# A change to a kernel

A Trainium2 kernel in raw Bass. Each change is traced through the code before it is run; then its result is given, and at the end why.

## The kernel

This version passes the check below. Parts that the changes do not touch are left out, as marked.

~~~python
import concourse.bass as bass
from concourse import mybir
from contextlib import ExitStack
def gated_block(nc, x, token_ids, ctx_w, g_xattn, g_ffn, gate_w, gate_b, val_w, val_b, out_w, out_b, out):
    f32, f16, bf16 = mybir.dt.float32, mybir.dt.float16, mybir.dt.bfloat16
    i32, u32 = mybir.dt.int32, mybir.dt.uint32
    ALU, ACT, AX = mybir.AluOpType, mybir.ActivationFunctionType, mybir.AxisListType
    P = 128
    B, S, D = x.shape
    N = B * S
    E = ctx_w.shape[0]
    H = gate_w.shape[0]
    KD = D // P
    TILES = N // P
    UNITS = TILES + E - 1
    COLS = N // P
    PER_EXPERT = 25000 // E
    HC = H // D
    G = H // P
    EPS = 1e-5
    MAGIC = 12582912.0
    H_SCALE, W_SCALE, GU_SCALE = 64.0, 256.0, 4.0
    QMAX = 127.0
    CEIL = MAGIC * P
    OFF = 2 * N
    XG, XT = 5, 4
    MEAN, RSTD, TOKEN, ROW = D, D + 1, D + 2, D + 3
    EARLY = 2
    BEFORE_EARLY = UNITS - 3
    W_SLOT = 8
    GAMMA_SLOT = (4, 8, 12)
    PAIRS = 3 * G // 2
    x_rows = x.rearrange("b s d -> (b s) d")
    out_rows = out.rearrange("b s d -> (b s) d")
    tok_v = token_ids.rearrange("b (q c) -> (b q) c", c=COLS)
    x1_rows = nc.dram_tensor("x1_rows", (N, ROW), f32, kind="Internal").ap()
    ctx = ExitStack()
    with ctx:
        def sb(name, shape, dt):
            return ctx.enter_context(nc.sbuf_tensor(name, shape, dt))
        def sem(name):
            return ctx.enter_context(nc.semaphore(name))
        raw = sb("raw", [P, 3 * G, D], f32)
        raw_flat = raw[:, :, :].rearrange("p g d -> p (g d)")
        tern = sb("tern", [P, 3 * G, D], bf16)
        w_hi = sb("w_hi", [P, E * KD, D], f16)
        w_lo = sb("w_lo", [P, E * KD, D], f16)
        xg = sb("xg", [P, XG, D], f32)
        h_sb = sb("h_sb", [P, D], f32)
        gu_sb = sb("gu_sb", [P, D], f32)
        turned = sb("turned", [P, 4, D], f16)
        hT_hi, hT_lo, guT_hi, guT_lo = (turned[:, i, :] for i in range(4))
        x1_sb = sb("x1_sb", [P, 2, ROW], f32)
        sign_sb = sb("sign_sb", [P, 2, 2 * D], bf16)
        ident32 = sb("ident32", [P, P], f32)
        ident16 = sb("ident16", [P, P], bf16)
        ones32 = sb("ones32", [P, P], f32)
        ones16 = sb("ones16", [P, P], bf16)
        before16 = sb("before16", [P, P], bf16)
        mask = sb("mask", [P, COLS + 1, E], bf16)
        tok = sb("tok", [P, COLS], i32)
        gather_at = sb("gather_at", [P, UNITS], u32)
        scatter_at = sb("scatter_at", [P, UNITS], u32)
        expert_row = sb("expert_row", [1, UNITS], i32)
        mean_var = sb("mean_var", [P, 2], f32)
        rstd = sb("rstd", [P, 1], f32)
        bn6 = sb("bn6", [P, 2, 6], f32)
        halves = sb("halves", [P, 2], f32)
        magic = sb("magic", [P, 2], f32)
        gates = sb("gates", [P, 2], f32)
        tanh_g = sb("tanh_g", [P, 2], f32)
        y_scale = sb("y_scale", [P, 1], f32)
        abs_sum = sb("abs_sum", [P, PAIRS], f32)
        gam = sb("gam", [P, 3], f32)
        inv_gam = sb("inv_gam", [P, 3], f32)
# ... lines 76 to 79 left out
        def flat_pair(buffer, p):
            return buffer[:, 2 * p:2 * p + 2, :].rearrange("p a b -> p (a b)").bitcast(f32)
# ... lines 82 to 106 left out
        def area(n, dt=f32):
            v = raw_flat[:, at[0]:at[0] + n]
            at[0] += n
            return v if dt == f32 else v.bitcast(dt)
# ... lines 111 to 113 left out
        v_pre = area(2 * D).rearrange("p (b d) -> p b d", b=2)
        x1_in = area(XT * ROW).rearrange("p (b d) -> p b d", b=XT)
        xn = area(D)
        xq = area(D)
# ... lines 118 to 129 left out
        bank = [ctx.enter_context(nc.psum_tensor(f"bank{i}", [P, D], f32)) for i in range(8)]
        hT_ps, a_ps, guT_ps, y_ps = bank[0:4]
        wT_ps = [bank[4][:, :].bitcast(bf16), bank[5][:, :].bitcast(bf16)]
        small = bank[6]
# ... lines 134 to 138 left out
        pool_groups = (9, 11, 13, 15)
        w_full = {n: flat_pair(tern, PAIRS - len(pool_groups) + i) for i, n in enumerate(pool_groups)}
        g_ps, v_ps = bank[0:2], bank[2:4]
        ziT_ps = wT_ps
        xiT_ps = bank[6][:, :].bitcast(bf16)[:, 0:D]
        o_ps = bank[7]
        tok_loaded, gates_loaded = sem("tok_loaded"), sem("gates_loaded")
        ctx_loaded = [sem(f"ctx_loaded{e}") for e in range(E)]
        raw_loaded = [sem(f"raw_loaded{n}") for n in range(12)]
        consts_made, consts32, consts16 = sem("consts_made"), sem("consts32"), sem("consts16")
        mask_made, prefix_done, hot_made, perm_done = sem("mask_made"), sem("prefix_done"), sem("hot_made"), sem("perm_done")
        route_step, gather_ready, scatter_ready, experts_ready = (
            sem("route_step"), sem("gather_ready"), sem("scatter_ready"), sem("experts_ready"))
        row_loaded, named = [sem(f"row_loaded{n}") for n in range(XT)], sem("named")
        w_full_made, wlo_pool = sem("w_full_made"), sem("wlo_pool")
        unit_hot_made, silu_first = sem("unit_hot_made"), sem("silu_first")
        ctxT_done, whi_made, wlo_made = sem("ctxT_done"), sem("whi_made"), sem("wlo_made")
        tanh_made, yscale_made = sem("tanh_made"), sem("yscale_made")
        gathered = [sem(f"gathered{n}") for n in range(XG)]
        scattered = [sem(f"scattered{n}") for n in range(2)]
        rstd_made = sem("rstd_made")
        unit_bn, unit_aggr, x1_bn, x1_stats, eps_added, x1_ready = (
            sem("unit_bn"), sem("unit_aggr"), sem("x1_bn"), sem("x1_stats"), sem("eps_added"), sem("x1_ready"))
        h_made, hT_done, hThi_made, hTlo_made = sem("h_made"), sem("hT_done"), sem("hThi_made"), sem("hTlo_made")
        a_done, silu_made, gu_made = sem("a_done"), sem("silu_made"), sem("gu_made")
        guT_done, guThi_made, guTlo_made = sem("guT_done"), sem("guThi_made"), sem("guTlo_made")
        y_done, x1_made = sem("y_done"), sem("x1_made")
        abs_summed, gam_done, gam_step, gam_made = sem("abs_summed"), sem("gam_done"), sem("gam_step"), sem("gam_made")
        rounded, signed, wT_done, wT_kept = sem("rounded"), sem("signed"), sem("wT_done"), sem("wT_kept")
        bias_loaded = sem("bias_loaded")
        x1_loaded = [sem(f"x1_loaded{n}") for n in range(XT)]
        xn_made, x_step, xs_made, xq_made, xi_made, xiT_done, xiT_kept = (
            sem("xn_made"), sem("x_step"), sem("xs_made"), sem("xq_made"), sem("xi_made"), sem("xiT_done"), sem("xiT_kept"))
        g_done, v_done, g_made, v_made, s_made, z_made = (
            sem("g_done"), sem("v_done"), sem("g_made"), sem("v_made"), sem("s_made"), sem("z_made"))
        zmax_made, z_step, zs_made, zq_made, zi_made, ziT_done, ziT_kept = (
            sem("zmax_made"), sem("z_step"), sem("zs_made"), *([sem(f"{name}{half}") for half in range(2)] for name in (
                "zq_made", "zi_made", "ziT_done", "ziT_kept")))
        xs2_made, zs2_made, outgam_made = sem("xs2_made"), sem("zs2_made"), sem("outgam_made")
        o_done, o_made, biased, stored = sem("o_done"), sem("o_made"), sem("biased"), [sem("stored0"), sem("stored1")]
        def group_read(engine, n):
            if n in pool_groups:
                engine.wait_ge(w_full_made, pool_groups.index(n) + 1)
            else:
                engine.wait_ge(wlo_made, n + 1 - sum(g < n for g in pool_groups))
        block = ctx.enter_context(nc.Block())
        def flat(ap):
            return ap.rearrange("p a b -> p (a b)")
        @block.sync
        def _(sp):
            sp.dma_start(tok[:, :], tok_v).then_inc(tok_loaded, 16)
            for e in range(E):
                sp.dma_start(raw[:, 2 * G + KD * e:2 * G + KD * (e + 1), :],
                             ctx_w[e, :, :].rearrange("(c p) d -> p c d", p=P)).then_inc(ctx_loaded[e], 16)
            sp.dma_start(gates[:, 0:1], g_xattn.partition_broadcast(P)).then_inc(gates_loaded, 16)
            sp.dma_start(gates[:, 1:2], g_ffn.partition_broadcast(P)).then_inc(gates_loaded, 16)
            for q in range(XG):
                sp.wait_ge(gathered[q], 16)
            for n in range(12):
                if n >= XG:
                    sp.wait_ge(gathered[n % XG], 16 * (n // XG + 1))
                m, q = n // 4, n % 4
                if m < 2:
                    w = (gate_w, val_w)[m]
                    rows = w[q * 4 * P:(q + 1) * 4 * P, :].rearrange("(g p) d -> p g d", p=P)
                    sp.dma_start(raw[:, m * G + 4 * q:m * G + 4 * q + 4, :], rows).then_inc(raw_loaded[n], 16)
                else:
                    if q == 0:
                        sp.wait_ge(ctxT_done, E * KD)
                    for k in range(KD):
                        cols = out_w[k * P:(k + 1) * P, q * 4 * P:(q + 1) * 4 * P].rearrange("p (g m) -> p g m", m=P)
                        sp.dma_start(raw[:, 2 * G + 4 * q:2 * G + 4 * q + 4, k * P:(k + 1) * P], cols).then_inc(raw_loaded[n], 16)
            sp.wait_ge(signed, G)
            sp.dma_start(bias_g, gate_b.partition_broadcast(P)).then_inc(bias_loaded, 16)
            sp.dma_start(bias_v, val_b.partition_broadcast(P)).then_inc(bias_loaded, 16)
            sp.dma_start(bias_o, out_b.partition_broadcast(P)).then_inc(bias_loaded, 16)
            def stored_units(count):
                for n in range(2):
                    sp.wait_ge(scattered[n], 16 * ((count + 1 - n) // 2))
            def load_rows(t, n):
                sp.dma_start(x1_in[:, n, :], x1_rows[bass.ds(t * P, P), :]).then_inc(x1_loaded[n], 16)
            def load_tokens(t, n):
                sp.dma_start(row_at[:, n:n + 1], x1_rows[bass.ds(t * P, P), TOKEN:ROW],
                             allow_slow_non_contiguous=True).then_inc(row_loaded[n], 16)
            stored_units(BEFORE_EARLY)
            for t in range(EARLY):
                load_rows(t, t)
                load_tokens(t, t)
            stored_units(UNITS)
            for t in range(EARLY, XT):
                load_rows(t, t)
                load_tokens(t, t)
            with sp.Fori(0, TILES // XT - 1) as r:
                for n in range(XT):
                    t = r * XT + n
                    sp.wait_ge(o_made, t + 1)
                    load_rows(t + XT, n)
                    sp.wait_ge(stored[n % 2], 32 * r + 16 * (n // 2) + 16)
                    load_tokens(t + XT, n)
            for n in range(2):
                sp.wait_ge(stored[n], 16 * TILES // 2)
        @block.gpsimd
        def _(pool):
            nc.gpsimd.memset(one[:, :], 1.0).then_inc(consts32, 1)
            nc.gpsimd.memset(mask[:, COLS, :], 0.0).then_inc(consts16, 1)
            nc.gpsimd.memset(ones16[:, :], 1.0).then_inc(consts16, 1)
            nc.gpsimd.memset(before16[:, :], 1.0).then_inc(consts_made, 1)
            pool.wait_ge(consts_made, 1)
            nc.gpsimd.affine_select(out=before16[:, :], in_=before16[:, :], compare_op=ALU.is_gt, fill=0.0,
                                    base=0, pattern=[[1, P]], channel_multiplier=-1).then_inc(consts16, 1)
            nc.gpsimd.memset(ident32[:, :], 0.0).then_inc(consts_made, 1)
            pool.wait_ge(consts_made, 2)
            nc.gpsimd.affine_select(out=ident32[:, :], in_=ident32[:, :], compare_op=ALU.not_equal, fill=1.0,
                                    base=0, pattern=[[-1, P]], channel_multiplier=1).then_inc(consts_made, 1)
            for ap, pattern, first, step in ((iota_unit, [[P, UNITS]], 0, 0), (iota_id, [[1, COLS]], 1, COLS),
                                             (iota_place, [[P, UNITS]], 0, 1), (iota_col, [[1, P]], 0, 0)):
                nc.gpsimd.iota(ap, pattern=pattern, base=first, channel_multiplier=step,
                               allow_small_or_imprecise_dtypes=True).then_inc(consts32, 1)
            for ap, value in ((halves[:, 0:1], -0.5), (halves[:, 1:2], EPS),
                              (magic[:, 0:1], MAGIC), (magic[:, 1:2], -MAGIC), (ones32[:, :], 1.0)):
                nc.gpsimd.memset(ap, value).then_inc(consts32, 1)
            pool.wait_ge(consts_made, 3)
            nc.gpsimd.tensor_copy(ident16[:, :], ident32[:, :]).then_inc(consts16, 1)
            def gather(j):
                if j >= XG:
                    pool.wait_ge(x1_made, j - XG + 1)
                nc.gpsimd.indirect_dma_start(
                    out=xg[:, j % XG, :], out_offset=None, in_=x_rows,
                    in_offset=bass.IndirectOffsetOnAxis(ap=gather_at[:, j:j + 1], axis=0)).then_inc(gathered[j % XG], 16)
            def scatter(j):
                if j == 0:
                    pool.wait_ge(scatter_ready, 1)
                if j == BEFORE_EARLY:
                    for t in range(EARLY):
                        pool.wait_ge(x1_loaded[t], 16)
                        pool.wait_ge(row_loaded[t], 16)
                pool.wait_ge(named, j + 1)
                pool.wait_ge(x1_ready, j + 1)
                nc.gpsimd.indirect_dma_start(
                    out=x1_rows, out_offset=bass.IndirectOffsetOnAxis(ap=scatter_at[:, j:j + 1], axis=0),
                    in_=x1_sb[:, j % 2, :], in_offset=None, bounds_check=N - 1, oob_is_err=False,
                ).then_inc(scattered[j % 2], 16)
            eps_adds = [0]
            def rstd_of(var, to, kind, stats, n, made):
                pool.wait_ge(stats, n + 1)
                if n:
                    pool.wait_ge(made, n)
                eps = var_eps[:, kind:kind + 1]
                nc.gpsimd.tensor_tensor(eps, var, halves[:, 1:2], ALU.add).then_inc(eps_added, 1)
                eps_adds[0] += 1
                pool.wait_ge(eps_added, eps_adds[0])
                nc.gpsimd.tensor_tensor(to, eps, halves[:, 0:1], ALU.pow).then_inc(made, 1)
            def unit_rstd(j):
                rstd_of(mean_var[:, 1:2], rstd[:, :], 0, unit_aggr, j, rstd_made)
            def x1_rstd(j):
                column = x1_sb[:, j % 2, RSTD:RSTD + 1]
                rstd_of(column, column, 1, x1_stats, j, x1_ready)
                nc.gpsimd.tensor_copy(x1_sb[:, j % 2, TOKEN:ROW].bitcast(u32), gather_at[:, j:j + 1]).then_inc(named, 1)
            def round_pair(p):
                m = p // (G // 2)
                if p % (G // 2) == 0:
                    pool.wait_ge(gam_made, m + 1)
                    for q in range(4):
                        pool.wait_ge(raw_loaded[4 * m + q], 16 if m < 2 else 16 * KD)
                w = flat(raw[:, 2 * p:2 * p + 2, :])
                nc.gpsimd.tensor_scalar(w, w, inv_gam[:, m:m + 1], magic[:, 0:1], ALU.mult, ALU.add).then_inc(rounded, 1)
            pool.wait_ge(consts32, 10)
            pool.wait_ge(gather_ready, 1)
            for j in range(XG):
                gather(j)
            unit_rstd(0)
            for i, n in enumerate(pool_groups):
                pool.wait_ge(w_full_made, i + 1)
                pool.wait_ge(whi_made, n + 1)
                nc.gpsimd.tensor_tensor(w_lo[:, n, :], w_full[n], w_hi[:, n, :], ALU.subtract).then_inc(wlo_pool, 1)
            unit_rstd(1)
            for j in range(UNITS + 2):
                if j + 2 < UNITS:
                    unit_rstd(j + 2)
                if j >= 2:
                    x1_rstd(j - 2)
                    scatter(j - 2)
                if XG <= j + XG - 1 < UNITS:
                    gather(j + XG - 1)
                if W_SLOT <= j + 1 < W_SLOT + PAIRS // 2:
                    round_pair(2 * (j + 1 - W_SLOT))
                    round_pair(2 * (j + 1 - W_SLOT) + 1)
            def zi_free(u):
                for half in range(2):
                    pool.wait_ge(ziT_done[half], u)
            def unshift_z(u, half):
                pool.wait_ge(consts32, 10)
                pool.wait_ge(zq_made[half], u)
                a, b = half * H // 2, (half + 1) * H // 2
                nc.gpsimd.tensor_scalar(zi[:, a:b], zq[:, a:b], magic[:, 1:2], one[:, 0:1],
                                        ALU.add, ALU.mult).then_inc(zi_made[half], 1)
            def z_chunk(t, c):
                pool.wait_ge(s_made, HC * t + c + 1)
                pool.wait_ge(v_made, HC * t + c + 1)
                nc.gpsimd.tensor_tensor(flat(z[:, bass.ds(t % 2, 1), c * D:(c + 1) * D]), s_post[:, c % 2, :],
                                        v_pre[:, c % 2, :], ALU.mult).then_inc(z_made, 1)
            def add_bias(t):
                pool.wait_ge(xn_made, t + 1)
                v = flat(x1_in[:, bass.ds(t % XT, 1), 0:D])
                nc.gpsimd.tensor_tensor(v, v, bias_o, ALU.add).then_inc(biased, 1)
            def store(former, n):
                pool.wait_ge(consts32, 10)
                pool.wait_ge(o_made, former)
                nc.gpsimd.indirect_dma_start(
                    out=out_rows, out_offset=bass.IndirectOffsetOnAxis(ap=row_at[:, n:n + 1].bitcast(u32), axis=0),
                    in_=y_out[:, n % 2, :], in_offset=None).then_inc(stored[n % 2], 16)
            def slot(t, n, before=True, before2=True, after=True, unit=True, last=False):
                dynamic = not isinstance(t, int)
                t = pool.snap(t) if dynamic else t
                former = pool.snap(t - 1) if dynamic else t - 1
                if unit:
                    z_chunk(t, 0)
                if after and before:
                    add_bias(t + 1)
                if unit:
                    z_chunk(t, 1)
                if before2:
                    zi_free(former)
                if unit:
                    z_chunk(t, 2)
                if before:
                    unshift_z(t, 0)
                if unit and not last:
                    z_chunk(t, 3)
                if before and not last:
                    unshift_z(t, 1)
                if before2:
                    store(former, (n - 2) % XT)
# ... lines 372 to 387 left out
        def _(pe):
# ... lines 389 to 419 left out
            def turn_h(j):
                pe.wait_ge(h_made, j + 1)
                for k in range(KD):
                    last = nc.tensor.transpose(hT_ps[:, k * P:(k + 1) * P], h_sb[:, k * P:(k + 1) * P], ident32[:, :])
                last.then_inc(hT_done, 1)
            def expert_of(j):
                return pe.value_load(expert_row[0:1, bass.ds(j, 1)], min_val=0, max_val=(E - 1) * KD)
            def product(acc, hi, lo, e4, low_parts=False, between=None):
                for i, (a, w) in enumerate(((hi, w_hi), (lo, w_hi), (hi, w_lo))):
                    if i == 2 and low_parts:
                        pe.wait_ge(wlo_made, E * KD - len(pool_groups))
                        pe.wait_ge(wlo_pool, len(pool_groups))
                    if i == 1 and between is not None:
                        between()
                    for k in range(KD):
                        last = nc.tensor.matmul(acc[:, :], a[:, k * P:(k + 1) * P], flat(w[:, bass.ds(e4 + k, 1), :]),
                                                start=(k == 0 and i == 0), stop=(k == KD - 1 and i == 2))
                return last
            def turn_gu(j):
                pe.wait_ge(gu_made, j + 1)
                for k in range(KD):
                    last = nc.tensor.transpose(guT_ps[:, k * P:(k + 1) * P], gu_sb[:, k * P:(k + 1) * P], ident32[:, :])
                last.then_inc(guT_done, 1)
            def turn_pair(p, b, first=False):
                pe.wait_ge(signed, p + 1)
                if not first:
                    pe.wait_ge(wT_kept, p - 1)
                for i in range(2):
                    for k in range(KD):
                        c = i * D + k * P
                        last = nc.tensor.transpose(wT_ps[b][:, c:c + P], sign_sb[:, b, c:c + P], ident16[:, :])
                last.then_inc(wT_done, 1)
            def slot(j, before=True, unit=True, after=True, pairs=False, first_pairs=False, low_parts=False, first=None):
                if before:
                    turn_gu(j - 1)
                if unit:
                    e4 = expert_of(j) if first is None else first
                    pe.wait_ge(hTlo_made, j + 1)
                    product(a_ps, hT_hi, hT_lo, e4, low_parts).then_inc(a_done, 1)
                if after:
                    turn_h(j + 1)
                if pairs:
                    for b in range(2):
                        turn_pair(2 * (j - W_SLOT - 1) + b, b, first_pairs)
                if before:
                    e4 = expert_of(j - 1)
                    pe.wait_ge(guTlo_made, j)
                    if not (isinstance(j, int) and j == 1):
                        pe.wait_ge(x1_made, j - 1)
                    product(y_ps, guT_hi, guT_lo, e4).then_inc(y_done, 1)
            def sum_gamma(m):
                pe.wait_ge(abs_summed, G // 2 * (m + 1))
                pe.wait_ge(consts32, 10)
                if m:
                    pe.wait_ge(gam_made, m)
                of = slice(G // 2 * m, G // 2 * (m + 1))
                nc.tensor.matmul(gam_ps[:, of], ones32[:, :], abs_sum[:, of], start=True, stop=True).then_inc(gam_done, 1)
            pe.wait_ge(experts_ready, 1)
            first = expert_of(0)
            group_read(pe, 6)
            turn_h(0)
            for n in range(E * KD - 2, E * KD):
                ctx_group(n)
            pe.wait_ge(whi_made, E * KD)
            group_read(pe, 7)
            slot(0, before=False, low_parts=True, first=first)
            for j in range(1, W_SLOT + 1):
                slot(j)
                if j in GAMMA_SLOT:
                    sum_gamma(GAMMA_SLOT.index(j))
            slot(W_SLOT + 1, pairs=True, first_pairs=True)
            with pe.Fori(W_SLOT + 2, GAMMA_SLOT[2] + 1) as j:
                slot(j, pairs=True)
            sum_gamma(2)
            with pe.Fori(GAMMA_SLOT[2] + 1, UNITS - 1) as j:
                slot(j, pairs=True)
            slot(UNITS - 1, after=False, pairs=True)
            def turn_x(t):
                pe.wait_ge(xi_made, t + 1)
                for k in range(KD):
                    last = nc.tensor.transpose(xiT_ps[:, k * P:(k + 1) * P], xi[:, k * P:(k + 1) * P], ident16[:, :])
                last.then_inc(xiT_done, 1)
            def gate_val(t, c, start=False, only=(0, 1)):
                n = HC * t + c
                for m in only:
                    ps, made, done = ((g_ps, g_made, g_done), (v_ps, v_made, v_done))[m]
                    if not (start and c < 2):
                        pe.wait_ge(made, n - 1)
                    for k in range(KD):
                        rhs = tern[:, m * G + c * KD:m * G + (c + 1) * KD, k * P:(k + 1) * P]
                        last = nc.tensor.matmul(ps[c % 2][:, :].rearrange("p (a b) -> p a b", b=P),
                                                flat(xiT[:, bass.ds(t % 2, 1), k * P:(k + 1) * P]), rhs, start=(k == 0), stop=(k == KD - 1))
                    last.then_inc(done, 1)
            def turn_z(t, half):
                pe.wait_ge(zi_made[half], t + 1)
                for k in range(G // 2):
                    c = half * H // 2 + k * P
                    last = nc.tensor.transpose(ziT_ps[half][:, k * P:(k + 1) * P], zi[:, c:c + P], ident16[:, :])
                last.then_inc(ziT_done[half], 1)
            def down(t, half, start=False):
                pe.wait_ge(ziT_kept[half], t + 1)
                if half == 0 and start:
                    pe.wait_ge(wT_kept, PAIRS)
                elif half == 0:
                    pe.wait_ge(o_made, t)
                for k in range(half * G // 2, (half + 1) * G // 2):
                    last = nc.tensor.matmul(o_ps[:, :], ziT[:, k, :], tern[:, 2 * G + k, :],
                                            start=(k == 0), stop=(k == G - 1))
                if half == 1:
                    last.then_inc(o_done, 1)
            def ffn_slot(t, unit=True, before=True, after=True, start=False, start_down=False):
                if unit:
                    pe.wait_ge(xiT_kept, t + 1)
                    gate_val(t, 0, start)
                if before:
                    turn_z(t - 2, 0)
                if unit:
# ... lines 537 to 553 left out
            pe.wait_ge(x1_made, UNITS - 1)
            product(y_ps, guT_hi, guT_lo, e4, between=lambda: turn_x(0)).then_inc(y_done, 1)
            pe.wait_ge(xiT_kept, 1)
            pe.wait_ge(wT_kept, G)
# ... lines 558 to 586 left out
        def _(act):
            act.wait_ge(consts32, 1)
            nc.scalar.activation(tanh_g[:, 0:1], one[:, :], ACT.Silu).then_inc(silu_first, 1)
            def w_high(n):
                act.wait_ge(ctxT_done, n + 1)
                nc.scalar.activation(w_hi[:, n, :], ctx_bank[n][:, :], ACT.Copy, scale=W_SCALE).then_inc(whi_made, 1)
                if n in pool_groups:
                    nc.scalar.activation(w_full[n], ctx_bank[n][:, :], ACT.Copy, scale=W_SCALE).then_inc(w_full_made, 1)
            for n in range(E * KD - 2):
                w_high(n)
            def h_hi(j):
                act.wait_ge(hT_done, j + 1)
                nc.scalar.activation(hT_hi, hT_ps[:, :], ACT.Copy, scale=H_SCALE).then_inc(hThi_made, 1)
            def silu(j):
                act.wait_ge(a_done, j + 1)
                nc.scalar.activation(gu_sb[:, :], a_ps[:, :], ACT.Silu, scale=1 / (H_SCALE * W_SCALE)).then_inc(silu_made, 1)
            def gu_hi(j):
                act.wait_ge(guT_done, j + 1)
                nc.scalar.activation(guT_hi, guT_ps[:, :], ACT.Copy, scale=GU_SCALE).then_inc(guThi_made, 1)
            def sum_abs(p):
                act.wait_ge(raw_loaded[p // 2], 16 if p < G else 16 * KD)
                if p:
                    act.wait_ge(abs_summed, p)
                if p == PAIRS - len(pool_groups):
                    act.wait_ge(wlo_pool, len(pool_groups))
                nc.scalar.activation(flat(tern[:, 2 * p:2 * p + 2, :]), flat(raw[:, 2 * p:2 * p + 2, :]), ACT.Abs,
                                     accum_out=abs_sum[:, p:p + 1]).then_inc(abs_summed, 1)
            def sign_pair(p, b, first=False):
                act.wait_ge(rounded, p + 1)
                if not first:
                    act.wait_ge(wT_done, p - 1)
                nc.scalar.activation(sign_sb[:, b, :], flat(raw[:, bass.ds(2 * p, 2), :]), ACT.Sign,
                                     bias=magic[:, 1:2]).then_inc(signed, 1)
            h_hi(0)
            for n in range(E * KD - 2, E * KD):
                w_high(n)
            act.wait_ge(gates_loaded, 32)
            act.wait_ge(silu_first, 1)
            nc.scalar.activation(tanh_g[:, :], gates[:, :], ACT.Tanh).then_inc(tanh_made, 1)
            def slot(j, before=True, unit=True, after=True, sums=False, pairs=False, first_pairs=False):
                if before:
                    gu_hi(j - 1)
                if sums and before:
                    sum_abs(2 * j)
                    sum_abs(2 * j + 1)
                if unit:
                    silu(j)
                if after:
                    h_hi(j + 1)
                if sums and not before:
                    sum_abs(2 * j)
                    sum_abs(2 * j + 1)
                if pairs:
                    for b in range(2):
                        sign_pair(2 * (j - W_SLOT) + b, b, first_pairs)
            for j in range(PAIRS // 2):
                slot(j, before=(j > 0), sums=True, pairs=(j >= W_SLOT), first_pairs=(j == W_SLOT))
            with act.Fori(PAIRS // 2, UNITS - 1) as j:
                slot(j, pairs=True)
            slot(UNITS - 1, after=False, pairs=True)
            def x_round(t):
                act.wait_ge(xs_made, t + 1)
                nc.scalar.activation(xq, xn, ACT.Identity, scale=flat(sc[:, bass.ds(t, 1), 2:3]),
                                     bias=magic[:, 0:1]).then_inc(xq_made, 1)
            def x_unshift(t, start=False):
                act.wait_ge(xq_made, t + 1)
                if not start:
                    act.wait_ge(xiT_done, t)
                nc.scalar.activation(xi, xq, ACT.Identity, bias=magic[:, 1:2]).then_inc(xi_made, 1)
            def x_keep(t):
                act.wait_ge(xiT_done, t + 1)
                nc.scalar.activation(flat(xiT[:, bass.ds(t % 2, 1), :]), xiT_ps, ACT.Copy).then_inc(xiT_kept, 1)
            def z_round(t, half, start=False):
                act.wait_ge(zs_made, t + 1)
                if not start:
                    act.wait_ge(zi_made[half], t)
                a, b = half * H // 2, (half + 1) * H // 2
                nc.scalar.activation(zq[:, a:b], flat(z[:, bass.ds(t % 2, 1), a:b]), ACT.Identity,
                                     scale=flat(sc[:, bass.ds(t, 1), 12:13]), bias=magic[:, 0:1]).then_inc(zq_made[half], 1)
            def silu_gate(t, c, start=False):
                n = HC * t + c
                act.wait_ge(g_made, n + 1)
                if not (start and c < 2):
                    act.wait_ge(z_made, n - 1)
                nc.scalar.activation(s_post[:, c % 2, :], g_pre[:, c % 2, :], ACT.Silu).then_inc(s_made, 1)
            def z_keep(t, half):
                act.wait_ge(ziT_done[half], t + 1)
                nc.scalar.activation(flat(ziT[:, half * G // 2:(half + 1) * G // 2, :]), ziT_ps[half], ACT.Copy).then_inc(ziT_kept[half], 1)
            def ffn_slot(t, unit=True, before=True, before2=True, after=True, start=False, start_z=False):
                if start_z:
                    x_round(2)
# ... lines 678 to 720 left out
        def _(dve):
            steps = [0]
            def then(ins):
                steps[0] += 1
                ins.then_inc(route_step, 1)
                dve.wait_ge(route_step, steps[0])
# ... lines 727 to 746 left out
            then(v.tensor_scalar(unit_a, slot_f, -(P - 1) / 2, CEIL, ALU.add, ALU.add))
            then(v.tensor_scalar(unit_f, unit_a, -CEIL, None, ALU.add))
            then(v.tensor_tensor(row_f, slot_f, unit_f, ALU.subtract))
            dve.wait_ge(consts32, 10)
            for c in range(COLS):
                v.tensor_scalar(row_hot[:, c, :], iota_col, row_f[:, c:c + 1], None, ALU.is_equal).then_inc(hot_made, 1)
                if c == 0:
                    then(v.tensor_tensor(unit_hot[:, 0, :, :], iota_unit.unsqueeze(1).broadcast_to([P, COLS, UNITS]),
# ... lines 755 to 757 left out
            dve.wait_ge(perm_done, 1)
            v.tensor_scalar(gather_at[:, :], perm_ps, -1.0, 0.0, ALU.add, ALU.max).then_inc(gather_ready, 1)
            then(v.tensor_scalar(exp_f[:, 0, :], iota_unit, base[:, 1:2], None, ALU.is_ge))
            for k in range(2, E):
                then(v.scalar_tensor_tensor(exp_f[:, k - 1, :], iota_unit, base[:, k:k + 1],
                                            exp_f[:, k - 2, :], ALU.is_ge, ALU.add))
            v.tensor_scalar(expert_row[:, :], exp_f[0:1, E - 2, :], float(KD), None, ALU.mult).then_inc(experts_ready, 1)
            def w_low(n):
                dve.wait_ge(whi_made, n + 1)
                v.scalar_tensor_tensor(w_lo[:, n, :], ctx_bank[n][:, :], W_SCALE, w_hi[:, n, :],
                                       ALU.mult, ALU.subtract).then_inc(wlo_made, 1)
            def unit_rows(j):
                return flat(xg[:, bass.ds(j % XG, 1), :])
            def norm(j):
                dve.wait_ge(rstd_made, j + 1)
                v.tensor_scalar(h_sb[:, :], unit_rows(j), mean_var[:, 0:1], rstd[:, 0:1],
                                ALU.subtract, ALU.mult).then_inc(h_made, 1)
            def unit_stats(j):
                dve.wait_ge(gathered[j % XG], j // XG * 16 + 16)
                v.bn_stats(bn6[:, 0, :], unit_rows(j)).then_inc(unit_bn, 1)
                dve.wait_ge(unit_bn, j + 1)
                if j:
                    dve.wait_ge(h_made, j)
                v.bn_aggr(mean_var[:, :], bn6[:, 0, :]).then_inc(unit_aggr, 1)
            def h_low(j):
                dve.wait_ge(hThi_made, j + 1)
                v.scalar_tensor_tensor(hT_lo, hT_ps[:, :], H_SCALE, hT_hi, ALU.mult, ALU.subtract).then_inc(hTlo_made, 1)
            def gu(j):
                dve.wait_ge(silu_made, j + 1)
                v.scalar_tensor_tensor(gu_sb[:, :], a_ps[:, :], 1 / (H_SCALE * W_SCALE), gu_sb[:, :],
                                       ALU.mult, ALU.mult).then_inc(gu_made, 1)
            def gu_low(j):
                dve.wait_ge(guThi_made, j + 1)
                v.scalar_tensor_tensor(guT_lo, guT_ps[:, :], GU_SCALE, guT_hi, ALU.mult, ALU.subtract).then_inc(guTlo_made, 1)
            def x1(j):
                dve.wait_ge(y_done, j + 1)
                if j >= 2:
                    dve.wait_ge(scattered[j % 2], 16 * (j // 2))
                v.scalar_tensor_tensor(x1_sb[:, j % 2, 0:D], y_ps[:, :], y_scale[:, 0:1], xg[:, j % XG, :],
                                       ALU.mult, ALU.add).then_inc(x1_made, 1)
            def x1_bn_stats(j):
                dve.wait_ge(x1_made, j + 1)
                v.bn_stats(bn6[:, 1, :], x1_sb[:, j % 2, 0:D]).then_inc(x1_bn, 1)
            def x1_aggr(j):
                dve.wait_ge(x1_bn, j + 1)
                v.bn_aggr(x1_sb[:, j % 2, MEAN:MEAN + 2], bn6[:, 1, :]).then_inc(x1_stats, 1)
            def keep_pair(p, b):
                dve.wait_ge(wT_done, p + 1)
                v.tensor_copy(flat(tern[:, 2 * p:2 * p + 2, :]), wT_ps[b]).then_inc(wT_kept, 1)
            def gamma(m):
                dve.wait_ge(gam_done, m + 1)
                v.tensor_reduce(gam_sum[:, m:m + 1], gam_ps[:, G // 2 * m:G // 2 * (m + 1)], AX.X, ALU.add).then_inc(gam_step, 1)
                dve.wait_ge(gam_step, 2 * m + 1)
                v.tensor_scalar(gam[:, m:m + 1], gam_sum[:, m:m + 1], 1 / (H * D), 1e-5, ALU.mult, ALU.max).then_inc(gam_step, 1)
                dve.wait_ge(gam_step, 2 * m + 2)
                v.reciprocal(inv_gam[:, m:m + 1], gam[:, m:m + 1]).then_inc(gam_made, 1)
            def padding_before():
                then(v.tensor_tensor(padding, ceiled, prefix_ps[:, COLS * E:(COLS + 1) * E], ALU.subtract))
                for k in range(1, E):
                    v.tensor_scalar(shift[:, k - 1, :], iota_unit, base[:, k:k + 1], padding[:, k - 1:k], ALU.is_ge, ALU.mult)
                then(v.tensor_scalar(absent, perm_ps, 0.5, float(OFF), ALU.is_lt, ALU.mult))
                then(v.tensor_tensor(place_of, iota_place, absent, ALU.add))
            def scatter_places():
                for k in range(1, E - 1):
                    then(v.tensor_tensor(place_of, place_of, shift[:, k - 1, :], ALU.subtract))
                v.tensor_tensor(scatter_at[:, :], place_of, shift[:, E - 2, :], ALU.subtract).then_inc(scatter_ready, 1)
# ... lines 824 to 835 left out
            dve.wait_ge(tanh_made, 1)
            v.tensor_scalar(y_scale[:, :], tanh_g[:, 0:1], 1 / (GU_SCALE * W_SCALE), None, ALU.mult).then_inc(yscale_made, 1)
            dve.wait_ge(yscale_made, 1)
            for j in range(UNITS):
# ... lines 840 to 866 left out
            def col(t, k, w=1):
                return flat(sc[:, bass.ds(t, 1), k:k + w])
            def tile_rows(t):
                return flat(x1_in[:, bass.ds(t % XT, 1), 0:D])
            def tile_norm(t, start=False):
                if not start:
                    dve.wait_ge(xq_made, t)
                of = bass.ds(t % XT, 1)
                v.tensor_scalar(xn, tile_rows(t), flat(x1_in[:, of, MEAN:MEAN + 1]), flat(x1_in[:, of, RSTD:RSTD + 1]),
                                ALU.subtract, ALU.mult).then_inc(xn_made, 1)
            def x_max(t):
                dve.wait_ge(xn_made, t + 1)
                v.tensor_reduce(col(t, 0), xn, AX.X, ALU.max, apply_absolute_value=True).then_inc(x_step, 1)
            def x_gamma(t):
                dve.wait_ge(x_step, 2 * t + 1)
                v.tensor_scalar(col(t, 1), col(t, 0), 1e-5, 1 / QMAX, ALU.max, ALU.mult).then_inc(x_step, 1)
            def x_scales(t):
                dve.wait_ge(x_step, 2 * t + 2)
                v.reciprocal(col(t, 2), col(t, 1)).then_inc(xs_made, 1)
                v.tensor_scalar(col(t, 3, 2), gam[:, 0:2], col(t, 1), None, ALU.mult).then_inc(xs2_made, 1)
            def pre_gate(t, c, start=False):
                n = HC * t + c
                if c == 0:
                    dve.wait_ge(xs2_made, t + 1)
                dve.wait_ge(g_done, n + 1)
                if not (start and c < 2):
                    dve.wait_ge(s_made, n - 1)
                v.scalar_tensor_tensor(g_pre[:, c % 2, :], g_ps[c % 2][:, :], col(t, 3), bias_g[:, c * D:(c + 1) * D],
                                       ALU.mult, ALU.add).then_inc(g_made, 1)
            def pre_val(t, c, start=False):
                n = HC * t + c
                dve.wait_ge(v_done, n + 1)
                if not (start and c < 2):
                    dve.wait_ge(z_made, n - 1)
                v.scalar_tensor_tensor(v_pre[:, c % 2, :], v_ps[c % 2][:, :], col(t, 4), bias_v[:, c * D:(c + 1) * D],
                                       ALU.mult, ALU.add).then_inc(v_made, 1)
            def z_max(t, c):
                dve.wait_ge(z_made, HC * t + c + 1)
                v.tensor_reduce(col(t, 5 + c), flat(z[:, bass.ds(t % 2, 1), c * D:(c + 1) * D]), AX.X, ALU.max,
                                apply_absolute_value=True).then_inc(zmax_made, 1)
            def z_max_all(t):
                dve.wait_ge(zmax_made, HC * t + HC)
                v.tensor_reduce(col(t, 9), col(t, 5, 4), AX.X, ALU.max).then_inc(z_step, 1)
            def z_gamma(t):
                dve.wait_ge(z_step, 2 * t + 2)
                v.tensor_scalar(col(t, 11), col(t, 9), 1e-5, 1 / QMAX, ALU.max, ALU.mult).then_inc(z_step, 1)
            def z_scales(t):
                dve.wait_ge(z_step, 2 * t + 3)
                v.reciprocal(col(t, 12), col(t, 11)).then_inc(zs_made, 1)
                v.tensor_tensor(col(t, 13), col(t, 11), out_gam[:, 0:1], ALU.mult).then_inc(zs2_made, 1)
            def finish(t, n, tokens):
                dve.wait_ge(o_done, t + 1)
                dve.wait_ge(biased, t + 1)
                dve.wait_ge(zs2_made, t + 1)
                dve.wait_ge(row_loaded[n], tokens)
                v.scalar_tensor_tensor(flat(y_out[:, bass.ds(t % 2, 1), :]), o_ps[:, :], col(t, 13), tile_rows(t),
                                       ALU.mult, ALU.add).then_inc(o_made, 1)
# ... lines 924 to 936 left out
            dve.wait_ge(bias_loaded, 48)
            v.tensor_scalar(bias_o, bias_o, tanh_g[:, 1:2], None, ALU.mult).then_inc(z_step, 1)
            v.tensor_tensor(out_gam[:, :], gam[:, 2:3], tanh_g[:, 1:2], ALU.mult).then_inc(outgam_made, 1)
            x1_aggr(UNITS - 2)
# ... lines 941 to 945 left out
            def unshift_z(u, half):
                dve.wait_ge(zq_made[half], u)
                dve.wait_ge(ziT_done[half], u - 1)
                a, b = half * H // 2, (half + 1) * H // 2
                v.tensor_scalar(zi[:, a:b], zq[:, a:b], -MAGIC, None, ALU.add).then_inc(zi_made[half], 1)
            def ffn_slot(r, n, before=True, after=True, start=False, last=False):
                t = r * XT + n
                pre_gate(t, 0, start)
# ... lines 954 to 1028 left out
_INS = ["x", "itok_BxS_13_99985", "ctx_2048", "g_xattn", "g_ffn", "L0_ffn_gate_w", "L0_ffn_gate_b",
        "L0_ffn_val_w", "L0_ffn_val_b", "L0_ffn_out_w", "L0_ffn_out_b"]
def kernel(**inputs):
# ... lines 1032 to 1036 left out
    for name in _INS:
        a = np.ascontiguousarray(inputs[name])
        arrays[f"in_{name}"] = a
        args.append(nc.dram_tensor(f"in_{name}", a.shape, mybir.dt.from_np(a.dtype), kind="ExternalInput").ap())
    out = nc.dram_tensor("out_0", inputs["x"].shape, mybir.dt.float32, kind="ExternalOutput").ap()
# ... lines 1042 to 1044 left out
~~~

## The check

Each version is built for the chip and then run in the instruction-level simulator with its race detector on. The run must end, and the outputs must be finite and agree with the reference within bounds. A version can fail by a data race, a semaphore race, a deadlock, NaN or inf, wrong values, a read of memory that it has not written, or a refusal by the build. The simulator fills memory that was never written with NaN and refuses most reads of bytes that still belong to an earlier tile.

## Change 1, to the kernel above

~~~diff
--- before.py
+++ after.py
@@ -23,12 +23,13 @@
     QMAX = 127.0
     CEIL = MAGIC * P
     OFF = 2 * N
-    XG, XT = 5, 4
+    XG, XT, XS = 5, 4, 3
     MEAN, RSTD, TOKEN, ROW = D, D + 1, D + 2, D + 3
     EARLY = 2
     BEFORE_EARLY = UNITS - 3
     W_SLOT = 8
-    GAMMA_SLOT = (4, 8, 12)
+    SUM_SLOT = 2
+    GAMMA_SLOT = (6, 10, 14)
     PAIRS = 3 * G // 2
     x_rows = x.rearrange("b s d -> (b s) d")
     out_rows = out.rearrange("b s d -> (b s) d")
@@ -50,7 +51,7 @@
         gu_sb = sb("gu_sb", [P, D], f32)
         turned = sb("turned", [P, 4, D], f16)
         hT_hi, hT_lo, guT_hi, guT_lo = (turned[:, i, :] for i in range(4))
-        x1_sb = sb("x1_sb", [P, 2, ROW], f32)
+        x1_sb = sb("x1_sb", [P, XS, ROW], f32)
         sign_sb = sb("sign_sb", [P, 2, 2 * D], bf16)
         ident32 = sb("ident32", [P, P], f32)
         ident16 = sb("ident16", [P, P], bf16)
@@ -155,7 +156,7 @@
         ctxT_done, whi_made, wlo_made = sem("ctxT_done"), sem("whi_made"), sem("wlo_made")
         tanh_made, yscale_made = sem("tanh_made"), sem("yscale_made")
         gathered = [sem(f"gathered{n}") for n in range(XG)]
-        scattered = [sem(f"scattered{n}") for n in range(2)]
+        scattered = [sem(f"scattered{n}") for n in range(XS)]
         rstd_made = sem("rstd_made")
         unit_bn, unit_aggr, x1_bn, x1_stats, eps_added, x1_ready = (
             sem("unit_bn"), sem("unit_aggr"), sem("x1_bn"), sem("x1_stats"), sem("eps_added"), sem("x1_ready"))
@@ -213,8 +214,8 @@
             sp.dma_start(bias_v, val_b.partition_broadcast(P)).then_inc(bias_loaded, 16)
             sp.dma_start(bias_o, out_b.partition_broadcast(P)).then_inc(bias_loaded, 16)
             def stored_units(count):
-                for n in range(2):
-                    sp.wait_ge(scattered[n], 16 * ((count + 1 - n) // 2))
+                for n in range(XS):
+                    sp.wait_ge(scattered[n], 16 * ((count + XS - 1 - n) // XS))
             def load_rows(t, n):
                 sp.dma_start(x1_in[:, n, :], x1_rows[bass.ds(t * P, P), :]).then_inc(x1_loaded[n], 16)
             def load_tokens(t, n):
@@ -276,8 +277,8 @@
                 pool.wait_ge(x1_ready, j + 1)
                 nc.gpsimd.indirect_dma_start(
                     out=x1_rows, out_offset=bass.IndirectOffsetOnAxis(ap=scatter_at[:, j:j + 1], axis=0),
-                    in_=x1_sb[:, j % 2, :], in_offset=None, bounds_check=N - 1, oob_is_err=False,
-                ).then_inc(scattered[j % 2], 16)
+                    in_=x1_sb[:, j % XS, :], in_offset=None, bounds_check=N - 1, oob_is_err=False,
+                ).then_inc(scattered[j % XS], 16)
             eps_adds = [0]
             def rstd_of(var, to, kind, stats, n, made):
                 pool.wait_ge(stats, n + 1)
@@ -291,9 +292,9 @@
             def unit_rstd(j):
                 rstd_of(mean_var[:, 1:2], rstd[:, :], 0, unit_aggr, j, rstd_made)
             def x1_rstd(j):
-                column = x1_sb[:, j % 2, RSTD:RSTD + 1]
+                column = x1_sb[:, j % XS, RSTD:RSTD + 1]
                 rstd_of(column, column, 1, x1_stats, j, x1_ready)
-                nc.gpsimd.tensor_copy(x1_sb[:, j % 2, TOKEN:ROW].bitcast(u32), gather_at[:, j:j + 1]).then_inc(named, 1)
+                nc.gpsimd.tensor_copy(x1_sb[:, j % XS, TOKEN:ROW].bitcast(u32), gather_at[:, j:j + 1]).then_inc(named, 1)
             def round_pair(p):
                 m = p // (G // 2)
                 if p % (G // 2) == 0:
@@ -317,9 +318,10 @@
                     unit_rstd(j + 2)
                 if j >= 2:
                     x1_rstd(j - 2)
+                if XG <= j + XG - 2 < UNITS:
+                    gather(j + XG - 2)
+                if j >= 2:
                     scatter(j - 2)
-                if XG <= j + XG - 1 < UNITS:
-                    gather(j + XG - 1)
                 if W_SLOT <= j + 1 < W_SLOT + PAIRS // 2:
                     round_pair(2 * (j + 1 - W_SLOT))
                     round_pair(2 * (j + 1 - W_SLOT) + 1)
@@ -627,21 +629,21 @@
                 if before:
                     gu_hi(j - 1)
                 if sums and before:
-                    sum_abs(2 * j)
-                    sum_abs(2 * j + 1)
+                    sum_abs(2 * (j - SUM_SLOT))
+                    sum_abs(2 * (j - SUM_SLOT) + 1)
                 if unit:
                     silu(j)
                 if after:
                     h_hi(j + 1)
                 if sums and not before:
-                    sum_abs(2 * j)
-                    sum_abs(2 * j + 1)
+                    sum_abs(2 * (j - SUM_SLOT))
+                    sum_abs(2 * (j - SUM_SLOT) + 1)
                 if pairs:
                     for b in range(2):
                         sign_pair(2 * (j - W_SLOT) + b, b, first_pairs)
-            for j in range(PAIRS // 2):
-                slot(j, before=(j > 0), sums=True, pairs=(j >= W_SLOT), first_pairs=(j == W_SLOT))
-            with act.Fori(PAIRS // 2, UNITS - 1) as j:
+            for j in range(SUM_SLOT + PAIRS // 2):
+                slot(j, before=(j > 0), sums=(j >= SUM_SLOT), pairs=(j >= W_SLOT), first_pairs=(j == W_SLOT))
+            with act.Fori(SUM_SLOT + PAIRS // 2, UNITS - 1) as j:
                 slot(j, pairs=True)
             slot(UNITS - 1, after=False, pairs=True)
             def x_round(t):
@@ -791,16 +793,16 @@
                 v.scalar_tensor_tensor(guT_lo, guT_ps[:, :], GU_SCALE, guT_hi, ALU.mult, ALU.subtract).then_inc(guTlo_made, 1)
             def x1(j):
                 dve.wait_ge(y_done, j + 1)
-                if j >= 2:
-                    dve.wait_ge(scattered[j % 2], 16 * (j // 2))
-                v.scalar_tensor_tensor(x1_sb[:, j % 2, 0:D], y_ps[:, :], y_scale[:, 0:1], xg[:, j % XG, :],
+                if j >= XS:
+                    dve.wait_ge(scattered[j % XS], 16 * (j // XS))
+                v.scalar_tensor_tensor(x1_sb[:, j % XS, 0:D], y_ps[:, :], y_scale[:, 0:1], xg[:, j % XG, :],
                                        ALU.mult, ALU.add).then_inc(x1_made, 1)
             def x1_bn_stats(j):
                 dve.wait_ge(x1_made, j + 1)
-                v.bn_stats(bn6[:, 1, :], x1_sb[:, j % 2, 0:D]).then_inc(x1_bn, 1)
+                v.bn_stats(bn6[:, 1, :], x1_sb[:, j % XS, 0:D]).then_inc(x1_bn, 1)
             def x1_aggr(j):
                 dve.wait_ge(x1_bn, j + 1)
-                v.bn_aggr(x1_sb[:, j % 2, MEAN:MEAN + 2], bn6[:, 1, :]).then_inc(x1_stats, 1)
+                v.bn_aggr(x1_sb[:, j % XS, MEAN:MEAN + 2], bn6[:, 1, :]).then_inc(x1_stats, 1)
             def keep_pair(p, b):
                 dve.wait_ge(wT_done, p + 1)
                 v.tensor_copy(flat(tern[:, 2 * p:2 * p + 2, :]), wT_ps[b]).then_inc(wT_kept, 1)
~~~

### Trace

1. The diff, hunk by hunk.
 - Constants: `XS = 3`, `SUM_SLOT = 2`, and `GAMMA_SLOT` goes from (4, 8, 12) to (6, 10, 14).
 - `x1_sb` becomes `[P, XS, ROW]`, and `scattered` becomes three semaphores.
 - `stored_units`: the per-slot counts use XS.
 - Pool `scatter` and `x1_rstd`: the index is `j % XS`.
 - Pool main loop: the gather is now `gather(j + XG - 2)`, placed between `x1_rstd` and `scatter`.
 - Act: the sums run in slots `SUM_SLOT` to `SUM_SLOT + PAIRS//2 - 1`, and the Fori starts later.
 - DVE `x1`, `x1_bn_stats`, `x1_aggr`: the index is `j % XS`, and the wait on `scattered` changes.

2. Shapes. One bank is `[P, D]` f32, so D = 512 and KD = 4. `z_chunk` 0 to 3 gives HC = 4, H = 2048, G = 16, PAIRS = 24. `pool_groups` ends at 15, which fits E = 4. TILES is not printed; 16 tiles fit a PAIRS schedule that ends near UNITS, giving UNITS = 19 and BEFORE_EARLY = 16. These are inferred values.

3. Space. Bytes per partition: raw 98304, tern 49152, w_hi and w_lo 32768, xg 10240, h_sb and gu_sb 4096, turned 4096, x1_sb 3*515*4 = 6180, sign_sb 4096. That is 208932. The identities, ones and before16 add 1792. The mask, token and index tensors add 428, and the small statistics about 216, for 211368. The Trainium skill puts usable space at about 208 KiB, or 212992. Rounding each tensor up to 32 bytes adds about 350. Lines 76 to 79 are left out; they plausibly hold a few narrow columns. The margin is near 1.2 KiB before them, so the sum fits as far as it is printed, with little to spare.

4. Is an `x1_sb` slot overwritten while its scatter still reads it? `dve.wait_ge(scattered[j % XS], 16 * (j // XS))`: j = 3 waits `scattered[0]` at 16, which is scatter 0. j = 10 waits `scattered[1]` at 48, which is scatters 1, 4, 7. j = 18 waits `scattered[0]` at 96, which is 0, 3, 6, 9, 12, 15. Each is exactly the earlier users of the slot. The full 16 per DMA means all data has moved, as the Trainium skill's DMA page says.

5. The other columns of that slot. `x1_aggr(j)` waits `x1_bn`, which follows `x1_made` and so x1(j). Pool's `rstd_of` waits `x1_stats` at j + 1 before writing RSTD, and the TOKEN copy follows that on Pool. The copy into TOKEN may start before the pow ends, but it touches other bytes. It is ordered after scatter j-3 because the DVE wait already passed. `scatter` still waits `named` and `x1_ready`, so all 515 columns are written first.

6. Can two increments meet one wait on `scattered[n]`? Scatter j+3 needs `x1_ready` j+4, hence x1(j+3), hence scatter j complete. Each semaphore therefore has one DMA in flight.

7. `stored_units`. With count 16: n = 0 gives 18//3 = 6 (0, 3, ..., 15), n = 1 gives 17//3 = 5 (1, ..., 13), n = 2 gives 16//3 = 5 (2, ..., 14). With count 19: 7, 6, 6. All are right. Scatter 16 would add to `scattered[1]`, but `if j == BEFORE_EARLY` makes Pool wait for both early loads, which SP issues after the first wait.

8. Gather coverage. XG <= j + 3 < 19 gives j = 2 to 15, so gathers 5 to 18 are each issued once. `gather(j+3)` waits `x1_made` at j - 1, meaning x1(j-2), the reader of slot (j+3) % 5 = (j-2) % 5. `x1_rstd(j-2)` already implies that x1, so the moved gather adds no wait.

9. Does the later gather starve Pool's own `unit_rstd(j + 2)`? At j = 3, `unit_rstd(5)` needs `unit_aggr` 6, hence gather 5, issued in j = 2. At j = 2, unit 4 came from the first five. At j = 16, unit 18 was gathered at 15. One trip of lead remains.

10. A cycle through DVE: gather 5 now sits behind `x1_rstd(0)`, which needs `x1_aggr(0)`. If DVE ran `unit_stats(5)` before `x1_aggr(0)`, nothing would move. The DVE loop at lines 840 to 866 is left out. `unit_stats(5)` aggregates after `h_made` 5, norm(4), so it fits slot 3, while the printed `x1_aggr(UNITS - 2)` after the loop fits `x1_aggr(j-2)` inside it, slot 2 for unit 0. No cycle follows from printed lines.

11. SP and raw. n = 5 waits `gathered[0]` at 32, gather 5, at Pool j = 2. n = 11 waits `gathered[1]` at 48, gather 11, at j = 8. Act uses `raw_loaded[11]` in slot 13 (p = 22). Supply stays ahead.

12. The sums. Act slot j handles p = 2(j-2) and the next: slots 2 to 5 give 0 to 7, slots 6 to 9 give 8 to 15, slots 10 to 13 give 16 to 23. PE's `sum_gamma` after slots 6, 10 and 14 waits `abs_summed` 8, 16, 24. All 24 pairs occur, none negative, since `sums=(j >= SUM_SLOT)`. Act's `sum_abs(20)`, now in slot 12, still waits `wlo_pool` before overwriting w_full's tern.

13. Rounding against the later gammas. Pool j = 7 runs `round_pair(0)` and waits `gam_made` 1, from PE slot 6. p = 8 comes at j = 11 and needs gamma after slot 10. p = 16 comes at j = 15 and needs gamma after slot 14. Is PE slot 14 waiting on anything Pool issues after that? `turn_h(15)` needs `unit_rstd(15)`, j = 13. Pairs 10 and 11 need rounding at j = 12. product y for 13 needs no newer Pool work. A gamma in DVE slot 14 would need at most gather 17 (j = 14). Closed on printed waits; the place of DVE's gamma call is left out.

14. PE loops: Fori(10, 15), `sum_gamma(2)`, Fori(15, 18), slot 18. No slot is skipped. Act: static 0 to 13, Fori(14, 18), then 18; sign pairs continue from p = 12 in slot 14.

15. `gam_ps` now is written later, in the same PE order and before `turn_x(0)`. The DVE reduction precedes `gam_made` 3, which gates the rounding and signing of pairs 16 on, so the gate is unchanged. The declaration of `gam_ps` is left out.

16. Three scatters may now be in flight instead of two. Real rows have distinct places and absent ones go past `bounds_check=N - 1`, so DRAM writes stay disjoint.

17. Weighing: no fault found. The riskiest new access is x1(j) writing slot j % 3, closed by `dve.wait_ge(scattered[j % XS], 16 * (j // XS))`. The remaining doubts are the tight SBUF total and the unprinted DVE order. The forecast is a pass.

Verdict before the run: it passes the check (chance of passing: 85 in 100).

### Result

The version deadlocked.

~~~text
DeadlockException: Deadlock detected!
simulate(): machine quiescent with 14 timeline(s) still parked — deadlock:
  Core 0: PE waits for DVE, DVE waits for PE.
  The program has branches, so an instruction said to be still to come may never run.
  Core 0: PE is stuck at I-2563 (EventSemaphore, just before kernel.py:437): guTlo_made (Sem167) is 10 and must be >= 11. DVE I-4343 (TensorScalarPtr, kernel.py:793) would add 1, but comes 3 instructions after I-4337, where DVE is stuck; 8 more instructions would add to it.
  Core 0: DVE is stuck at I-
~~~

## Trying a fix

PE is stuck with `guTlo_made` at 10, needing 11: that is `slot(11)` waiting for `gu_low(10)`. DVE stands three instructions before it, on PE; the message is cut before DVE's wait. PE tests `j in GAMMA_SLOT` only in `for j in range(1, W_SLOT + 1)`, slots 1 to 8. The old (4, 8, 12) put sums 0 and 1 there; `GAMMA_SLOT = (6, 10, 14)` leaves only sum 0, and after slot 14 comes `sum_gamma(2)`. `sum_gamma(1)` is never emitted, so `gam_done` stays 1. DVE's `gamma(1)` needs 2, and is likely the parked wait. The repair can emit `sum_gamma(1)` after slot 10 and before slot 11. Splitting PE's loop there keeps the new slots; moving the constant back would drop the intended shift. Sum 2 is already explicit.

~~~diff
--- before.py
+++ after.py
@@ -491,5 +491,8 @@
                     sum_gamma(GAMMA_SLOT.index(j))
             slot(W_SLOT + 1, pairs=True, first_pairs=True)
-            with pe.Fori(W_SLOT + 2, GAMMA_SLOT[2] + 1) as j:
+            for j in range(W_SLOT + 2, GAMMA_SLOT[1] + 1):
+                slot(j, pairs=True)
+            sum_gamma(1)
+            with pe.Fori(GAMMA_SLOT[1] + 1, GAMMA_SLOT[2] + 1) as j:
                 slot(j, pairs=True)
             sum_gamma(2)
~~~

PE runs slot 10 statically, issues sum 1, then loops over slots 11 to 14. `sum_gamma(1)` needs `abs_summed` 16, reached in Act slot 9, and `gam_made` 1, so it does not block, and `gam_done` reaches 2 before PE needs `gu_low(10)`. Pool's rounding at j = 11 and j = 15 follows the gammas by one slot, as the first one did at j = 7. The left-out DVE loop could still hide an ordering fault around `gamma(2)`, but a pass is likely. Chance of passing: 88 in 100.

The patched version passed the check.

The run confirms that the emitted `sum_gamma(1)` clears the deadlock and that the check finds no second fault behind it; the patched version was not run on a chip. DVE's parked wait on `gamma(1)` was a guess at left-out lines, and the pass agrees with it without printing that wait. This cures the fault: the missing matmul and its increment exist again. It gives up nothing of the change; slot 10 is merely unrolled.

## Why change 1 failed

The code gives the rule: a wait can pass only if the increments that it counts are emitted. Before the change, 4 and 8 lay inside the static loop and the literal call served 12. Even without the stop in slot 11, `sum_gamma(2)` would wait for a `gam_made` that needs `gamma(1)`. A chip would hang too (not run); the Trainium skill's hang page names unsatisfiable semaphore waits as a usual cause.

The trace in hindsight. Step 12 went wrong: "PE's `sum_gamma` after slots 6, 10 and 14 waits `abs_summed` 8, 16, 24." It took the tuple's values for call sites and never ran PE's loop. Step 14 did list the PE loops, "Fori(10, 15), `sum_gamma(2)`, Fori(15, 18)", but tested only that "No slot is skipped", not that each sum is called. Step 13 then built on a "gamma after slot 10" that no line emits, and step 17's "no fault found" inherits it. Step 15 shares the error: without `sum_gamma(1)` the middle columns of `gam_ps` never get their sums, and `gam_made` never reaches 3.

Running the printed `range(1, W_SLOT + 1)` with `W_SLOT = 8` against the new tuple, and then counting `gam_done` against the wait in `gamma`, would have shown the hang. The ring arithmetic in steps 4, 7, 8 and 9 holds and is not involved.

To carry over. When a constant that selects loop trips is moved, list which emitted call each value now reaches, static loop and Fori separately, and count the increments against the last wait.
